# Decoder layer: self-attention, cross-attention and a ternary gated feed-forward network

A Trainium2 kernel in raw Bass, and a series of changes to it. Each change is traced through the code, then its result is given.

The kernel pipelines batches through `run_stages`: pass i does self-attention for batch i, cross-attention for batch i − 1 and the feed-forward part for batch i − 2. Setup multiplies the weights into a score matrix and a value matrix from a ring of five load slots, and ternarises the feed-forward weights. Cross-attention computes 32 score tiles twice, once for maxima (`s1`, `cross_max`) and once for exponentials (`s2`, `exps`); `add_tile` sums the exponentials into four `Psum` slices for `denom`, and `pv` applies them to `keys_t`. The tensor engine writes eight named PSUM banks, scalar and vector read them, gpsimd does reductions and tile sums, and sync issues the printed loads. Counting semaphores order everything, with `at(batch, count)` turning a batch number and a per-batch count into a threshold.

## The inputs

The reference program's inputs, by name, type and shape:

~~~text
x: float32 [16, 256, 512]
ctx_2048: float32 [16, 256, 512]
L0_attn_Wq: float32 [3, 512, 512]
L0_attn_Wk: float32 [3, 512, 512]
L0_attn_Wv: float32 [3, 512, 512]
L0_attn_fc_w: float32 [512, 512]
L0_attn_fc_b: float32 [512]
L0_xattn_gamma: float32 []
L0_ffn_W_up: float32 [2048, 512]
L0_ffn_W_gate: float32 [2048, 512]
L0_ffn_W_down: float32 [512, 2048]
~~~

## The kernel

This version passes the check below. Parts that the changes do not touch are left out, as marked.

~~~python
from contextlib import ExitStack
import concourse.bass as bass
from concourse import mybir
F32 = mybir.dt.float32
F16 = mybir.dt.float16
ACT = mybir.ActivationFunctionType
ALU = mybir.AluOpType
AXX = mybir.AxisListType.X
RMAX = bass.bass_isa.ReduceOp.max
P = 128
EPS_LN = 1e-5
EPS_Q = 1e-8
class Signal:
    def __init__(self, sem, per, by=1):
        self.sem, self.per, self.by = sem, per, by
    def at(self, batch, count):
        return (batch * self.per + count) * self.by
def decoder_layer(nc, x, xT, ctx_n, ctx_t, wq, wk, wv, fcT, fcb, gamma, wu, wg, wd, out):
    B, N, E = x.shape
    H = wq.shape[0]
    F = wu.shape[1]
    KT = E // P
    MT = N // P
    DH = 32
    XH = N // DH
    HG = P // DH
    FT = F // P
    PAIRS = FT // 2
    assert (E, N, XH, PAIRS, H, MT, KT) == (512, 256, 8, 8, 3, 2, 4)
    TOP = 1024.0
    DOWN = 2.0 ** -14
    WTOP = 4096.0
    QS = 64.0
    KTOP = 4096.0
    MROW = 4096.0
    X2S = 32.0
    HS = 2.0 ** -13
    ESC = 1.0 / (DOWN * TOP ** 3 * E ** 0.5)
    ASC = 1.0 / (DOWN * WTOP * H * TOP ** 2)
    XSC = 1.0 / (QS * KTOP * DH ** 0.5)
    DSC = 1.0 / (HS * X2S * X2S)
    BLOCKS = [("G", 0, 0), ("G", 0, 1), ("G", 1, 0), ("G", 1, 1), ("S", 0, 0), ("G", 2, 0), ("G", 2, 1),
              ("S", 1, 0), ("S", 2, 0)] + [("V", h, m) for h in range(H) for m in range(MT)]
    GV = [j for j, b in enumerate(BLOCKS) if b[0] != "S"]
    SB = [j for j, b in enumerate(BLOCKS) if b[0] == "S"]
    NBLK = len(BLOCKS)
    NGV = len(GV)
    TILES = XH * KT
    GT = TILES // MT
    XT = (12, 14)
# ... lines 51 to 57 left out
    with ExitStack() as ctx:
        def sb(name, shape, dt):
            return ctx.enter_context(nc.sbuf_tensor(name, shape, dt))
        def signal(name, per, by=1):
            return Signal(ctx.enter_context(nc.semaphore(name)), per, by)
        bank = {n: ctx.enter_context(nc.psum_tensor("bank_" + n, [P, 512], F32))
                for n in ("L0", "L1", "S0", "S1", "U", "G", "O", "T")}
        L = [bank["L0"], bank["L1"]]
        S = [bank["S0"], bank["S1"]]
        BANK = ([bank["U"], bank["G"]] + L) * 4
        BANK = BANK[:NBLK] + [L[1], L[0]]
        T16 = bank["T"][:, :].bitcast(F16)
        def s1_tiles(i, j):
            if isinstance(i, int) and i == 1:
                late = NBLK - S1_BLOCKS // 2
                return range(2 * (j - late), 2 * (j - late + 1)) if j >= late else range(0)
            return s1_of[j]
        def s1_bank(t):
            return S[1] if t >= S1_BLOCKS else S[t % 2]
        def s2_banks(ffn):
            return [S[0]] if ffn else [S[0], bank["U"], bank["G"]]
        A = sb("score_matrix", [P, 2, H, KT, E], F16)
        Bm = sb("value_matrix", [P, 2, H, KT, E], F16)
        Wu = sb("ternary_up", [P, KT, F], F16)
        Wg = sb("ternary_gate", [P, KT, F], F16)
# ... lines 83 to 138 left out
                wd_place[:, 0:2048], wd_place[:, 2048:4096]]
        raw = [Bm[:, :, :, :, :].rearrange("p s h k e -> p (s h k e)").bitcast(F32), work_b[:, :]]
        stg = work_c[:, :].rearrange("p (c f) -> p c f", c=4)
        consts = signal("consts", 0)
        small_ld = signal("small_ld", 0, 16)
        w_ld = [signal(f"w_ld{n}", 0, 16) for n in range(5)]
        ab_mm = signal("ab_mm", 0)
        ab_ev = signal("ab_ev", 0)
        f_ld = [signal(f"f_ld{n}", 0, 16) for n in range(4)]
        f_abs = signal("f_abs", 0)
        f_tot = signal("f_tot", 0)
        f_mm = signal("f_mm", 0)
        prep = signal("prep", 0)
# ... lines 152 to 192 left out
        nt_mm = signal("nt_mm", MT)
        nm_hi = signal("nm_hi", MT)
        nm_lo = signal("nm_lo", MT)
        nm_st = signal("nm_st", 2 * MT, 16)
        s2_mm = signal("s2_mm", TILES)
        s2_exp = signal("s2_exp", TILES)
        p_add = signal("p_add", TILES)
        pv_mm = signal("pv_mm", 8)
        den_mm = signal("den_mm", MT)
        den_inv = signal("den_inv", 2 * MT)
        o_read = signal("o_read", MT)
        x1_copy = signal("x1_copy", 1)
        y2_rdy = signal("y2_rdy", MT)
# ... lines 206 to 226 left out
        pause, pause_x, pause_c = (sc[:, n:n + 1] for n in (18, 19, 20))
        def run_stages(eng, stage_of):
            flags = lambda i: (i < B, 1 <= i <= B, 2 <= i <= B + 1, i + 1 < B, i >= 3)
            for i in range(3):
                stage_of(i, *flags(i))
            with eng.Fori(3, B - 1) as i:
                stage_of(i, *flags(3))
            for i in range(B - 1, B + 3):
                stage_of(i, *flags(i))
        def exp_tiles(u, ffn):
            return Pe if ffn or u % 2 == 0 else Pe_too
        def add_tile(eng, ops, b, n, ffn):
            v = n % HG
            tiles = exp_tiles(n // HG, ffn)
            eng.wait_ge(s2_exp.sem, s2_exp.at(b, n + 1))
            if n % GT < HG:
                if v == 0:
                    eng.wait_ge(den_mm.sem, den_mm.at(b, n // GT))
                ops.tensor_tensor(Psum[:, v, :], tiles[:, v, :], ones[:, 0:1].to_broadcast([P, E]),
                                  ALU.mult).then_inc(p_add.sem, 1)
            else:
                eng.wait_ge(p_add.sem, p_add.at(b, n - HG + 1))
                ops.tensor_tensor(Psum[:, v, :], Psum[:, v, :], tiles[:, v, :], ALU.add).then_inc(p_add.sem, 1)
        SEQ = [(wq, 0), (wk, 0), (wq, 1), (wk, 1), (wq, 2), (wk, 2), (fcT, None), (wv, 0), (wv, 1), (wv, 2)]
        SLOT = [0, 1, 2, 3, 4, 0, 1, 2, 3, 4]
        LOADS = [1] * 10
        loads_of = lambda n: sum(LOADS[m] for m in range(n + 1) if SLOT[m] == SLOT[n])
        SLOT_READ = {5: KT, 6: KT, 7: 2 * KT, 8: 2 * KT, 9: 3 * KT}
        B_SPLIT = (2, 3, 4)
        F_SUM = (7, 18)
        ring_of = lambda n: ring[SLOT[n]]
        @block.sync
        def _(sp):
            def load_w(n):
                w, h = SEQ[n]
                src = (w[h] if h is not None else w).rearrange("(k p) e -> p k e", p=P)
                if n in SLOT_READ:
                    sp.wait_ge(ab_mm.sem, ab_mm.at(0, SLOT_READ[n]))
                dst = ring_of(n)[:, :].rearrange("p (k e) -> p k e", k=KT)
                for k in range(0, KT, KT // LOADS[n]):
                    rows = slice(k, k + KT // LOADS[n])
                    sp.dma_start(dst[:, rows, :], src[:, rows, :]).then_inc(w_ld[SLOT[n]].sem, 16)
            def load_f(m, c):
                src = [wu, wg, wd][m].rearrange("(k p) f -> p k f", p=P)
                sp.wait_ge(quant.sem, quant.at(0, 4 * (m - 1) + c + 1)) if m else None
                if m < 2:
                    sp.dma_start(stg[:, c, :], src[:, c, :]).then_inc(f_ld[c].sem, 16)
                else:
                    sp.dma_start(stg[:, c, :].rearrange("p (k e) -> p k e", e=E),
                                 src[:, 4 * c:4 * c + 4, :]).then_inc(f_ld[c].sem, 16)
            for n in range(2):
                load_w(n)
            sp.dma_start(stage[:, :].rearrange("p (k n) -> p k n", k=KT),
                         xT[0].rearrange("(k p) n -> p k n", p=P)).then_inc(xT_ld.sem, 16)
            for n in range(2, 4):
                load_w(n)
            for c in range(4):
                load_f(0, c)
            for n in range(4, 10):
                load_w(n)
            sp.dma_start(fcb_b[:, :], fcb.partition_broadcast(P)).then_inc(small_ld.sem, 16)
            sp.dma_start(gam[:, :], gamma.partition_broadcast(P)).then_inc(small_ld.sem, 16)
            for c in range(4):
                load_f(1, c)
            for c in range(4):
                load_f(2, c)
            def stages(i, att, cross, ffn, nxt, last_out):
                b, f = i - 1, i - 2
                if cross:
                    sp.wait_ge(consts.sem, 7)
                    sp.wait_ge(pv_mm.sem, pv_mm.at(b - 1, 8))
                    sp.dma_start(keys_t[:, :, :], ctx_t[b].rearrange("(k p) n -> p k n", p=P)).then_inc(
                        ct_ld.sem, 16)
                if att:
# ... lines 301 to 340 left out
        def _(pool):
            g = nc.gpsimd
            g.memset(ones[:, :], 1.0).then_inc(consts.sem, 1)
            g.memset(mhalf[:, :], -0.5).then_inc(consts.sem, 1)
            g.memset(eps[:, :], EPS_LN).then_inc(consts.sem, 1)
            g.memset(id16[:, :], 0.0).then_inc(consts.sem, 1)
            g.memset(id32[:, :], 0.0).then_inc(consts.sem, 1)
            pool.wait_ge(consts.sem, consts.at(0, 5))
            for t in (id16, id32):
                g.affine_select(out=t[:, :], in_=t[:, :], compare_op=ALU.not_equal, fill=1.0, base=0,
                                pattern=[[-1, P]], channel_multiplier=1).then_inc(consts.sem, 1)
            def all_max(rdy, done, dst, src, b, k=1):
                pool.wait_ge(rdy.sem, rdy.at(b, k))
                if not isinstance(b, int):
                    g.tensor_tensor(pause_c if rdy is am_c_rdy else pause_x, mhalf[:, 0:1], mhalf[:, 0:1],
                                    ALU.add)
                g.partition_all_reduce(dst, src, P, RMAX).then_inc(done.sem, 1)
            def rstd_of(r, b):
                pool.wait_ge(ln_ag[r].sem, ln_ag[r].at(b, MT))
                g.tensor_tensor(ve[r][:, :], mv[r][:, :, 1], eps[:, :], ALU.add).then_inc(ln_ve[r].sem, 1)
                pool.wait_ge(ln_ve[r].sem, ln_ve[r].at(b, 1))
                g.tensor_tensor(rstd[r][:, :], ve[r][:, :], mhalf[:, :], ALU.pow).then_inc(ln_rs[r].sem, 1)
            all_max(am_x_rdy, amr_x_rdy, amr_x, am_x, 0)
            all_max(am_w_rdy, amr_w_rdy, amr_w, am_w, 0, 1)
            all_max(am_w_rdy, amr_w_rdy, amr_w, am_w, 0, 2)
            pool.wait_ge(ab_lo.sem, ab_lo.at(0, 2 * H))
            g.memset(Kst[96:98, :, :], MROW).then_inc(krow.sem, 1)
            pool.wait_ge(krow.sem, krow.at(0, 1))
            pool.wait_ge(small_ld.sem, small_ld.at(0, 2))
            def stages(i, att, cross, ffn, nxt, last_out):
                b, f = i - 1, i - 2
                if last_out:
                    rstd_of(2, i - 3)
                if ffn:
                    rstd_of(1, f)
                if att:
                    all_max(am_c_rdy, amr_c_rdy, amr_c, am_c, i)
                    pool.wait_ge(xn_ld.sem, xn_ld.at(i, 1))
                    g.tensor_tensor(xn[:, :, :], xn[:, :, :],
                                    fcb_b[:, :].rearrange("p (a e) -> p a e", a=1).to_broadcast([P, MT, E]),
                                    ALU.add).then_inc(xb_rdy.sem, 1)
                if nxt and not cross:
                    all_max(am_x_rdy, amr_x_rdy, amr_x, am_x, i + 1)
                for u in range(8):
                    if u == 2 and att:
                        rstd_of(0, i)
                    if u == 5 and nxt and cross:
                        all_max(am_x_rdy, amr_x_rdy, amr_x, am_x, i + 1)
                    if cross and ffn:
                        for v in range(HG):
                            add_tile(pool, g, b, u * HG + v, ffn)
            run_stages(pool, stages)
        @block.scalar
        def _(act):
            a = nc.scalar
            def split_hi(dst, n, h):
                act.wait_ge(sw_rdy.sem, sw_rdy.at(0, n + 1))
                if n:
                    act.wait_ge(ab_lo.sem, ab_lo.at(0, H))
                a.activation(dst[:, 0, h].rearrange("p k e -> p (k e)"), raw[n][:, h * KT * E:(h + 1) * KT * E],
                             ACT.Copy, scale=s_w).then_inc(ab_hi.sem, 1)
            def xT_split_hi(b):
                act.wait_ge(xs_step.sem, xs_step.at(b, 3))
                a.activation(xTs[:, 0].rearrange("p k n -> p (k n)"), stage[:, :], ACT.Copy,
                             scale=s_x).then_inc(xT_hi.sem, 1)
            for t in range(2 * H * KT):
                n, row = t // (H * KT), t % (H * KT)
                act.wait_ge(ab_mm.sem, ab_mm.at(0, t + 1))
                a.activation(raw[n][:, row * E:(row + 1) * E], BANK[t % 4][:, :], ACT.Copy).then_inc(ab_ev.sem, 1)
                if t == H * KT:
# ... lines 411 to 413 left out
            def stages(i, att, cross, ffn, nxt, last_out):
                b, f = i - 1, i - 2
                def weight_hi(h):
                    act.wait_ge(wsc_rdy.sem, wsc_rdy.at(i, h + 1))
                    for m in range(MT):
                        last = a.activation(ws[:, 0, h, m, :], we[:, h % 2, m, :], ACT.Copy,
                                            scale=r4[:, h, m:m + 1])
                    last.then_inc(w_hi.sem, 1)
                for j, (kind, h, m) in enumerate(BLOCKS):
                    if isinstance(i, int) and i == 0 and j in B_SPLIT:
                        split_hi(Bm, 1, B_SPLIT.index(j))
                    if att:
                        act.wait_ge(l_mm.sem, l_mm.at(i, j + 1))
                        if kind == "S":
                            act.wait_ge(bias_rdy.sem, bias_rdy.at(i, h + 1))
                            if h == 2:
                                act.wait_ge(w_lo.sem, w_lo.at(i, 1))
                            for mt in range(MT):
                                last = a.activation(we[:, h % 2, mt, :], BANK[j][:, mt * N:mt * N + N], ACT.Exp,
# ... lines 433 to 435 left out
                        else:
                            dst = (Gs[:, h % 2, 0, 2 * m:2 * m + 2, :].rearrange("p k n -> p (k n)")
                                   if kind == "G" else Vs[:, 0, h, m, :])
                            a.activation(dst, BANK[j][:, :], ACT.Copy, scale=DOWN).then_inc(gv_hi.sem, 1)
                        if j - 1 in SB:
                            weight_hi(SB.index(j - 1))
                    if ffn and j == 10:
                        act.wait_ge(x2_rdy.sem, x2_rdy.at(f, 1))
                        if cross:
                            for grp in range(MT):
                                act.wait_ge(q_st[grp].sem, q_st[grp].at(b, 3 * HG))
                        a.activation(hl[:, 0].rearrange("p m e -> p (m e)"),
                                     x2[:, :, :].rearrange("p m e -> p (m e)"), ACT.Copy,
                                     scale=X2S).then_inc(x2_hi.sem, 1)
                    if cross and j == 10:
                        act.wait_ge(q_lo.sem, q_lo.at(b, 1))
                        a.activation(x1[:, :, :].rearrange("p m e -> p (m e)"),
                                     xn[:, :, :].rearrange("p m e -> p (m e)"), ACT.Copy).then_inc(x1_copy.sem, 1)
                    if att and j == 11:
                        act.wait_ge(cs_step.sem, cs_step.at(i, 3))
                        for grp in range(MT):
                            act.wait_ge(k_st[grp].sem, k_st[grp].at(i - 1, 3 * HG))
                        a.activation(ksplit[:, 0].rearrange("p m e -> p (m e)"), stage[:, :], ACT.Copy,
                                     scale=s_c).then_inc(k_hi.sem, 1)
                    if ffn and j in XT:
                        s = XT.index(j)
                        act.wait_ge(xt_mm.sem, xt_mm.at(f, s + 1))
                        a.activation(x2T[:, s].rearrange("p k n -> p (k n)"), T16, ACT.Copy).then_inc(
                            xt_ev.sem, 1)
                def exps(u, v):
                    n = u * HG + v
                    act.wait_ge(s2_mm.sem, s2_mm.at(b, n + 1))
                    held = HG if ffn else 2 * HG
                    if n >= held:
                        act.wait_ge(p_add.sem, p_add.at(b, n - held + 1))
                    banks = s2_banks(ffn)
                    a.activation(exp_tiles(u, ffn)[:, v, :], banks[n % len(banks)][:, :], ACT.Exp, scale=xsc).then_inc(s2_exp.sem, 1)
                def hidden_hi(u):
                    act.wait_ge(p_rdy.sem, p_rdy.at(f, u + 1))
                    a.activation(hs[:, u % 2, 0].rearrange("p e n -> p (e n)"), th[:, u % 2, :],
                                 ACT.Copy).then_inc(h_hi.sem, 1)
                if nxt and not cross:
                    act.wait_ge(l_mm.sem, l_mm.at(i, NBLK))
                    xT_split_hi(i + 1)
                for u in range(8):
                    if cross:
                        if u == 0:
                            act.wait_ge(xsc_rdy.sem, xsc_rdy.at(b, 1))
                        exps(u, 0)
                    if ffn and u:
# ... lines 486 to 488 left out
                    if ffn:
                        act.wait_ge(u_mm.sem, u_mm.at(f, u + 1))
                        a.activation(th[:, u % 2, :], bank["U"][:, :], ACT.Tanh, scale=half_u).then_inc(
                            th_rdy.sem, 1)
                    if cross:
                        exps(u, 2)
                        exps(u, 3)
                    if u == 2 and att:
                        act.wait_ge(x1_rdy.sem, x1_rdy.at(i, 1))
                        if ffn:
                            act.wait_ge(xt_mm.sem, xt_mm.at(f, 2))
                        a.activation(hl[:, 0].rearrange("p m e -> p (m e)"),
                                     xn[:, :, :].rearrange("p m e -> p (m e)"), ACT.Copy,
# ... lines 502 to 508 left out
        def _(pe):
            t_ = nc.tensor
            pe.wait_ge(consts.sem, consts.at(0, 7))
            def abs_sum(m):
                pe.wait_ge(f_tot.sem, f_tot.at(0, m + 1))
                t_.matmul(bank["O"][:, m:m + 1], ones[:, :], tot[:, m:m + 1], start=True,
                          stop=True).then_inc(f_mm.sem, 1)
            for t in range(2 * H * KT):
                h, et = t // KT % H, t % KT
                if t < H * KT:
                    nl, nr = 2 * h, 2 * h + 1
                else:
                    nl, nr = 7 + h, 6
                if et == 0:
                    for n in (nl, nr):
                        pe.wait_ge(w_ld[SLOT[n]].sem, w_ld[SLOT[n]].at(0, loads_of(n)))
                if t >= 4:
                    pe.wait_ge(ab_ev.sem, ab_ev.at(0, t - 3))
                lhs = ring_of(nl).rearrange("p (k e) -> p k e", k=KT)
                rhs = ring_of(nr).rearrange("p (k e) -> p k e", k=KT)
                for k in range(KT):
                    last = t_.matmul(BANK[t % 4][:, :], lhs[:, k, et * P:(et + 1) * P], rhs[:, k, :],
                                     start=(k == 0), stop=(k == KT - 1))
                last.then_inc(ab_mm.sem, 1)
                if t in F_SUM:
                    abs_sum(F_SUM.index(t))
            def split_products(dst, terms, between=None):
                for n, (lhs, rhs) in enumerate(terms):
                    if between and n == len(terms) // 2:
                        between()
                    last = t_.matmul(dst, lhs, rhs, start=(n == 0), stop=(n == len(terms) - 1))
                return last
            PARTS = ((0, 0), (0, 1), (1, 0))
            def stages(i, att, cross, ffn, nxt, last_out):
                b, f = i - 1, i - 2
                def s1(t):
                    h, qt = t // KT, t % KT
                    if t % GT == 0:
                        grp = t // GT
                        pe.wait_ge(q_st[grp].sem, q_st[grp].at(b, 3 * HG))
                        pe.wait_ge(k_st[grp].sem, k_st[grp].at(b, 3 * HG))
                    if t == 0:
                        pe.wait_ge(s2_exp.sem, s2_exp.at(b - 1, TILES))
                        pe.wait_ge(s1_max.sem, s1_max.at(b - 1, TILES))
                    elif t >= S1_BLOCKS:
                        pe.wait_ge(s1_max.sem, s1_max.at(b, t))
                    elif t >= 2:
                        pe.wait_ge(s1_max.sem, s1_max.at(b, t - 1))
                    t_.matmul(s1_bank(t)[:, :], Qst[0:96, h, qt * P:(qt + 1) * P], Kst[0:96, h, :], start=True,
                              stop=True).then_inc(s1_mm.sem, 1)
                def max_rows(grp):
                    pe.wait_ge(s1_max.sem, s1_max.at(b, GT * (grp + 1)))
                    if ffn:
                        pe.wait_ge(xt_ev.sem, xt_ev.at(f, grp + 1))
                    t_.transpose(bank["T"][0:GT, 0:P], xmx[:, GT * grp:GT * (grp + 1)],
                                 id32[:, :]).then_inc(nt_mm.sem, 1)
                def denom(batch, grp):
                    pe.wait_ge(p_add.sem, p_add.at(batch, (grp + 1) * GT))
                    pe.wait_ge(nm_lo.sem, nm_lo.at(batch, MT))
                    for v in range(HG):
                        last = t_.matmul(bank["T"][v * DH:(v + 1) * DH, :], ones[:, 0:DH], Psum[:, v, :],
                                         start=True, stop=True, skip_group_check=True)
                    last.then_inc(den_mm.sem, 1)
                for j, (kind, h, m) in enumerate(BLOCKS):
                    pend = list(s1_tiles(i, j)) if cross else []
                    def s1_next():
                        if pend:
                            s1(pend.pop(0))
                    if att:
# ... lines 578 to 589 left out
                        elif j < 4:
                            if ffn:
                                pe.wait_ge(y3_rdy.sem, y3_rdy.at(f - 1, MT))
                            pe.wait_ge(y1_rdy.sem, y1_rdy.at(i - 1, MT))
                        elif (j - 4) in SB:
                            pe.wait_ge(e_done.sem, e_done.at(i, SB.index(j - 4) + 1))
# ... lines 596 to 654 left out
                def s2(u, v):
                    n = u * HG + v
                    h, lt = HG * (u // KT) + v, u % KT
                    if n % GT == 0:
                        pe.wait_ge(nm_st.sem, nm_st.at(b, 2 * (n // GT + 1)))
                        pe.wait_ge(krow.sem, krow.at(0, 1))
                    banks = s2_banks(ffn)
                    if n >= len(banks):
                        pe.wait_ge(s2_exp.sem, s2_exp.at(b, n + 1 - len(banks)))
                    if n == 0:
                        pe.wait_ge(s1_max.sem, s1_max.at(b, S1_BLOCKS))
                    t_.matmul(banks[n % len(banks)][:, :], Kst[0:98, h, lt * P:(lt + 1) * P], Qst[0:98, h, :], start=True,
                              stop=True).then_inc(s2_mm.sem, 1)
                def hidden(u, W, dst, done, free):
                    for e in range(2):
                        v = 2 * (dst is bank["G"]) + e
                        if ffn:
                            if e == 0:
                                pe.wait_ge(free.sem, free.at(f, u))
                            cols = slice((2 * u + e) * P, (2 * u + e + 1) * P)
                        for s in range(2):
                            if ffn:
                                for k in range(KT):
                                    last = t_.matmul(dst[:, e * N:(e + 1) * N], W[:, k, cols], x2T[:, s, k, :],
                                                     start=(s == 0 and k == 0), stop=(s == 1 and k == KT - 1))
                                if e == 1 and s == 1:
                                    last.then_inc(done.sem, 1)
                            if cross and s == 0:
                                s2(u, v)
                            if cross and s == 1 and u < S1_SLOTS:
                                s1(S1_BLOCKS + HG * u + v)
                def down(u):
                    pe.wait_ge(h_lo.sem, h_lo.at(f, u + 1))
                    if u == 0:
                        if att:
                            pe.wait_ge(y1_rdy.sem, y1_rdy.at(i, MT))
                        pe.wait_ge(y3_rdy.sem, y3_rdy.at(f - 1, MT))
                    for n in range(MT):
# ... lines 693 to 698 left out
                def pv(u):
                    grp, lt = u // KT, u % KT
                    if u == 0:
                        pe.wait_ge(ct_ld.sem, ct_ld.at(b, 1))
                    if lt == 0:
                        pe.wait_ge(o_read.sem, o_read.at(b, grp))
                    pe.wait_ge(s2_exp.sem, s2_exp.at(b, HG * (u + 1)))
                    for v in range(HG):
                        c0 = grp * P + v * DH
                        last = t_.matmul(bank["O"][v * DH:(v + 1) * DH, :], keys_t[:, lt, c0:c0 + DH],
                                         exp_tiles(u, ffn)[:, v, :],
                                         start=(lt == 0), stop=(lt == KT - 1), skip_group_check=True)
                    last.then_inc(pv_mm.sem, 1)
                if ffn:
                    pe.wait_ge(xt_ev.sem, xt_ev.at(f, 2))
                if cross and not ffn:
                    ahead = len(s2_banks(ffn))
                    for n in range(TILES + ahead):
                        if n < TILES:
                            s2(n // HG, n % HG)
                        if n < HG * S1_SLOTS:
                            s1(S1_BLOCKS + n)
                        if n == HG * S1_SLOTS:
                            max_rows(1)
                        if n >= ahead and (n - ahead) % HG == HG - 1:
                            pv((n - ahead) // HG)
                        if n - ahead == GT - 1:
                            denom(b, 0)
                for u in range(8 if ffn else 0):
                    if u == KT and cross:
                        denom(b, 0)
                    hidden(u, Wu, bank["U"], u_mm, t_rdy)
                    hidden(u, Wg, bank["G"], g_mm, p_rdy)
                    if ffn and u:
                        down(u - 1)
# ... lines 734 to 741 left out
        def _(dve):
            v_ = nc.vector
            steps = [0]
            def step(ins):
                steps[0] += 1
                ins.then_inc(prep.sem, 1)
                dve.wait_ge(prep.sem, prep.at(0, steps[0]))
            def x_absmax(b):
                dve.wait_ge(xT_ld.sem, xT_ld.at(b, 1))
                v_.tensor_reduce(am_x, stage[:, :], AXX, ALU.max, apply_absolute_value=True).then_inc(
                    am_x_rdy.sem, 1)
            def x_scales(b):
                dve.wait_ge(amr_x_rdy.sem, amr_x_rdy.at(b, 1))
                v_.tensor_scalar(amr_x, amr_x, 1e-30, None, ALU.max).then_inc(xs_step.sem, 1)
                dve.wait_ge(xs_step.sem, xs_step.at(b, 1))
                v_.reciprocal(inv_x, amr_x).then_inc(xs_step.sem, 1)
                dve.wait_ge(xs_step.sem, xs_step.at(b, 2))
                v_.tensor_scalar(s_x, inv_x, TOP, None, ALU.mult).then_inc(xs_step.sem, 1)
            def x_scales_back():
                v_.scalar_tensor_tensor(esc, amr_x, amr_x, c_esc, ALU.mult, ALU.mult).then_inc(xs_step.sem, 1)
                v_.tensor_tensor(asc, amr_x, c_asc, ALU.mult).then_inc(xs_step.sem, 1)
            def x_lo(b):
                dve.wait_ge(xT_hi.sem, xT_hi.at(b, 1))
                v_.scalar_tensor_tensor(xTs[:, 1].rearrange("p k n -> p (k n)"), stage[:, :], s_x,
                                        xTs[:, 0].rearrange("p k n -> p (k n)"), ALU.mult,
                                        ALU.subtract).then_inc(xT_lo.sem, 1)
            def matrix_part(n, h):
                dve.wait_ge(ab_ev.sem, ab_ev.at(0, (n * H + h + 1) * KT))
                return v_.tensor_reduce(wmax[:, n, h:h + 1], raw[n][:, h * KT * E:(h + 1) * KT * E], AXX, ALU.max,
                                        apply_absolute_value=True)
            def matrix_max(n):
                for h in range(2 * (1 - n), H):
                    last = matrix_part(n, h)
                step(last)
                v_.tensor_reduce(am_w, wmax[:, n, :], AXX, ALU.max).then_inc(am_w_rdy.sem, 1)
            def matrix_scale(n, back, const):
                dve.wait_ge(amr_w_rdy.sem, amr_w_rdy.at(0, n + 1))
                step(v_.tensor_scalar(amr_w, amr_w, 1e-30, None, ALU.max))
                step(v_.reciprocal(inv_w, amr_w))
                step(v_.tensor_scalar(back, amr_w, const, None, ALU.mult))
                v_.tensor_scalar(s_w, inv_w, TOP, None, ALU.mult).then_inc(sw_rdy.sem, 1)
            def matrix_lo(dst, n, h):
                dve.wait_ge(ab_hi.sem, ab_hi.at(0, n * H + h + 1))
                v_.scalar_tensor_tensor(dst[:, 1, h].rearrange("p k e -> p (k e)"),
                                        raw[n][:, h * KT * E:(h + 1) * KT * E], s_w,
                                        dst[:, 0, h].rearrange("p k e -> p (k e)"), ALU.mult,
                                        ALU.subtract).then_inc(ab_lo.sem, 1)
            def abs_part(m, c):
                dve.wait_ge(f_ld[c].sem, f_ld[c].at(0, m + 1))
                return v_.tensor_reduce(part[:, m, 4 * c:4 * c + 4],
                                        stg[:, c, :].rearrange("p (q e) -> p q e", e=E), AXX, ALU.add,
                                        apply_absolute_value=True)
            def abs_total(m):
                v_.tensor_reduce(tot[:, m:m + 1], part[:, m, :], AXX, ALU.add).then_inc(f_tot.sem, 1)
            def threshold(m):
                dve.wait_ge(f_mm.sem, f_mm.at(0, m + 1))
                step(v_.tensor_scalar(mean_w[:, m:m + 1], bank["O"][:, m:m + 1], 1.0 / (E * F), EPS_Q, ALU.mult,
                                      ALU.add))
                step(v_.tensor_scalar(thr[:, m:m + 1], mean_w[:, m:m + 1], 0.5, None, ALU.mult))
                step(v_.tensor_scalar(nthr[:, m:m + 1], mean_w[:, m:m + 1], -0.5, None, ALU.mult))
            def quantize(m, c):
                W = [Wu, Wg, Wd][m]
                dst = W[:, c, :] if m < 2 else W[:, 4 * c:4 * c + 4, :].rearrange("p k e -> p (k e)")
                step(v_.tensor_scalar(dst, stg[:, c, :], nthr[:, m:m + 1], None, ALU.is_lt))
                v_.scalar_tensor_tensor(dst, stg[:, c, :], thr[:, m:m + 1], dst, ALU.is_gt,
                                        ALU.subtract).then_inc(quant.sem, 1)
            def ln_stats(r, b, src, m):
                v_.bn_stats(bst[r][:, m, :], src[:, m, :]).then_inc(ln_st[r].sem, 1)
                if m == MT - 1:
                    dve.wait_ge(ln_st[r].sem, ln_st[r].at(b, MT))
                    v_.memset(pause, 0.0)
                    for n in range(MT):
                        v_.bn_aggr(mv[r][:, n, :], bst[r][:, n, :]).then_inc(ln_ag[r].sem, 1)
            def ln_apply(r, b, dst, src):
                dve.wait_ge(ln_rs[r].sem, ln_rs[r].at(b, 1))
                for m in range(MT):
                    last = v_.tensor_scalar(dst[:, m, :], src[:, m, :], mv[r][:, m, 0:1], rstd[r][:, m:m + 1],
                                            ALU.subtract, ALU.mult)
                return last
# ... lines 821 to 840 left out
            matrix_max(1)
            dve.wait_ge(small_ld.sem, small_ld.at(0, 2))
            def beside_first(j):
                if j == 0:
# ... lines 845 to 858 left out
            def stages(i, att, cross, ffn, nxt, last_out):
                b, f = i - 1, i - 2
                def weight_scale(h):
                    dve.wait_ge(e_done.sem, e_done.at(i, h + 1))
                    v_.reciprocal(rs[:, h, :], sm[:, h, :]).then_inc(sum_inv.sem, 1)
                    dve.wait_ge(sum_inv.sem, sum_inv.at(i, h + 1))
                    v_.tensor_scalar(r4[:, h, :], rs[:, h, :], WTOP, None, ALU.mult).then_inc(wsc_rdy.sem, 1)
                def weight_lo(h):
                    dve.wait_ge(w_hi.sem, w_hi.at(i, h + 1))
                    for m in range(MT):
                        last = v_.scalar_tensor_tensor(ws[:, 1, h, m, :], we[:, h % 2, m, :], r4[:, h, m:m + 1],
                                                       ws[:, 0, h, m, :], ALU.mult, ALU.subtract)
                    last.then_inc(w_lo.sem, 1)
                def cross_max(t):
                    dve.wait_ge(s1_mm.sem, s1_mm.at(b, t + 1))
                    v_.tensor_reduce(xmx[:, t:t + 1], s1_bank(t)[:, :], AXX, ALU.max).then_inc(s1_max.sem, 1)
                def neg_max(grp):
                    dve.wait_ge(nt_mm.sem, nt_mm.at(b, grp + 1))
                    dve.wait_ge(nm_st.sem, nm_st.at(b - 1, 2 * MT))
                    v_.tensor_scalar(nm[:, grp, 0, :], bank["T"][0:GT, 0:P], -1.0 / MROW, None,
                                     ALU.mult).then_inc(nm_hi.sem, 1)
                    dve.wait_ge(nm_hi.sem, nm_hi.at(b, grp + 1))
                    v_.scalar_tensor_tensor(nm[:, grp, 1, :], bank["T"][0:GT, 0:P], -1.0 / MROW,
                                            nm[:, grp, 0, :], ALU.mult, ALU.subtract).then_inc(nm_lo.sem, 1)
                def cross_inv(batch, grp, half):
                    cols = slice(half * E // 2, (half + 1) * E // 2)
                    dve.wait_ge(den_mm.sem, den_mm.at(batch, grp + 1))
                    v_.reciprocal(den[:, cols], bank["T"][:, cols]).then_inc(den_inv.sem, 1)
                def cross_out(batch, grp):
                    dve.wait_ge(den_inv.sem, den_inv.at(batch, 2 * (grp + 1)))
                    dve.wait_ge(pv_mm.sem, pv_mm.at(batch, KT * (grp + 1)))
                    v_.tensor_tensor(den, bank["O"][:, :], den, ALU.mult).then_inc(o_read.sem, 1)
                    dve.wait_ge(o_read.sem, o_read.at(batch, grp + 1))
                    if grp == 0:
                        dve.wait_ge(x1_copy.sem, x1_copy.at(batch, 1))
                    v_.scalar_tensor_tensor(x1[:, grp, :], den, gam[:, 0:1], x1[:, grp, :], ALU.mult,
                                            ALU.add).then_inc(y2_rdy.sem, 1)
                for j, (kind, h, m) in enumerate(BLOCKS):
                    if cross:
                        for t in s1_tiles(i, j)[:1]:
                            cross_max(t)
                    if att:
                        bk = BANK[j]
                        if kind == "S":
                            dve.wait_ge(l_mm.sem, l_mm.at(i, j + 1))
                            v_.tensor_reduce(cm[:, h, :], bk[:, :].rearrange("p (m n) -> p m n", m=MT), AXX,
                                             ALU.max).then_inc(cmax.sem, 1)
                            dve.wait_ge(cmax.sem, cmax.at(i, h + 1))
                            v_.tensor_scalar(nb[:, h, :], cm[:, h, :], esc, -1.0, ALU.mult,
# ... lines 908 to 968 left out
                if att:
                    dve.wait_ge(xb_rdy.sem, xb_rdy.at(i, 1))
                    for n in range(MT):
                        dve.wait_ge(l_mm.sem, l_mm.at(i, NBLK + n + 1))
                        v_.scalar_tensor_tensor(xn[:, n, :], BANK[NBLK + n][:, :], asc, xn[:, n, :], ALU.mult,
                                                ALU.add).then_inc(y1_rdy.sem, 1)
                if nxt and not cross:
                    dve.wait_ge(y1_rdy.sem, y1_rdy.at(i, MT))
                    x_scales_back()
                def pair_t(u):
                    dve.wait_ge(th_rdy.sem, th_rdy.at(f, u + 1))
                    v_.scalar_tensor_tensor(th[:, u % 2, :], th[:, u % 2, :], 1.0, bank["U"][:, :], ALU.add,
                                            ALU.mult).then_inc(t_rdy.sem, 1)
                def pair_lo(u):
                    dve.wait_ge(h_hi.sem, h_hi.at(f, u + 1))
                    v_.tensor_tensor(hs[:, u % 2, 1].rearrange("p e n -> p (e n)"), th[:, u % 2, :],
                                     hs[:, u % 2, 0].rearrange("p e n -> p (e n)"),
                                     ALU.subtract).then_inc(h_lo.sem, 1)
                def pair_p(u):
                    dve.wait_ge(g_mm.sem, g_mm.at(f, u + 1))
                    dve.wait_ge(t_rdy.sem, t_rdy.at(f, u + 1))
                    v_.scalar_tensor_tensor(th[:, u % 2, :], th[:, u % 2, :], HS / 2, bank["G"][:, :], ALU.mult,
                                            ALU.mult).then_inc(p_rdy.sem, 1)
                for u in range(8):
                    def maxes(*tiles):
                        if cross and u < S1_SLOTS:
                            for v in tiles:
                                cross_max(S1_BLOCKS + HG * u + v)
                    if cross and not ffn:
                        if u == KT:
                            cross_inv(b, 0, 0)
                            cross_inv(b, 0, 1)
                            cross_out(b, 0)
                        for v in range(HG):
                            add_tile(dve, v_, b, u * HG + v, ffn)
                            maxes(v)
                    else:
                        maxes(0, 1)
                    if u == KT and cross and ffn:
                        cross_inv(b, 0, 0)
                    if ffn and u:
                        pair_lo(u - 1)
                    if ffn:
                        pair_t(u)
                    if u == KT and cross and ffn:
                        cross_inv(b, 0, 1)
                        cross_out(b, 0)
                    if ffn:
                        maxes(2, 3)
                    if ffn:
                        pair_p(u)
                    if u < MT and att:
                        dve.wait_ge(y1_rdy.sem, y1_rdy.at(i, MT))
                        ln_stats(0, i, xn, u)
                    if u == 2 and att:
# ... lines 1024 to 1037 left out
                if ffn:
                    pair_lo(PAIRS - 1)
                    dve.wait_ge(dn_mm.sem, dn_mm.at(f, PAIRS))
                    for n in range(MT):
                        v_.scalar_tensor_tensor(x2[:, n, :], L[n][:, :], gd, x2[:, n, :], ALU.mult,
                                                ALU.add).then_inc(y3_rdy.sem, 1)
                    dve.wait_ge(y3_rdy.sem, y3_rdy.at(f, MT))
            run_stages(dve, stages)
def kernel(x, ctx_2048, L0_attn_Wq, L0_attn_Wk, L0_attn_Wv, L0_attn_fc_w, L0_attn_fc_b, L0_xattn_gamma,
# ... lines 1047 to 1061 left out
    args = [nc.dram_tensor("in_" + n, a.shape, mybir.dt.from_np(a.dtype), kind="ExternalInput").ap()
            for n, a in arrays.items()]
    result = nc.dram_tensor("result", x.shape, F32, kind="ExternalOutput").ap()
# ... lines 1065 to 1068 left out
~~~

## The check

Each version is built for the chip and then run in the instruction-level simulator with its race detector on. The run must end, and the outputs must be finite and agree with the reference within bounds. A version can fail by a data race (a PSUM bank conflict among them), a semaphore race, a deadlock, NaN or inf, wrong values, a read of memory that it has not written, or a refusal by the build. The simulator fills memory that was never written with NaN and refuses most reads of bytes that still belong to an earlier tile.

## Change 1, to the kernel above

~~~diff
--- before.py
+++ after.py
@@ -72,8 +72,11 @@
                 late = NBLK - S1_BLOCKS // 2
                 return range(2 * (j - late), 2 * (j - late + 1)) if j >= late else range(0)
             return s1_of[j]
-        def s1_bank(t):
-            return S[1] if t >= S1_BLOCKS else S[t % 2]
+        def s1_banks(t, ffn):
+            return S if t < S1_BLOCKS else [S[1]] if ffn else L + [S[1]]
+        def s1_bank(t, ffn):
+            banks = s1_banks(t, ffn)
+            return banks[(t if t < S1_BLOCKS else t - S1_BLOCKS) % len(banks)]
         def s2_banks(ffn):
             return [S[0]] if ffn else [S[0], bank["U"], bank["G"]]
         A = sb("score_matrix", [P, 2, H, KT, E], F16)
@@ -142,6 +145,7 @@
         consts = signal("consts", 0)
         small_ld = signal("small_ld", 0, 16)
         w_ld = [signal(f"w_ld{n}", 0, 16) for n in range(5)]
+        row_ld = [signal(f"row_ld{k}", 0, 16) for k in range(4)]
         ab_mm = signal("ab_mm", 0)
         ab_ev = signal("ab_ev", 0)
         f_ld = [signal(f"f_ld{n}", 0, 16) for n in range(4)]
@@ -249,8 +253,7 @@
                 ops.tensor_tensor(Psum[:, v, :], Psum[:, v, :], tiles[:, v, :], ALU.add).then_inc(p_add.sem, 1)
         SEQ = [(wq, 0), (wk, 0), (wq, 1), (wk, 1), (wq, 2), (wk, 2), (fcT, None), (wv, 0), (wv, 1), (wv, 2)]
         SLOT = [0, 1, 2, 3, 4, 0, 1, 2, 3, 4]
-        LOADS = [1] * 10
-        loads_of = lambda n: sum(LOADS[m] for m in range(n + 1) if SLOT[m] == SLOT[n])
+        whole_loads = lambda n: SLOT[2:n + 1].count(SLOT[n])
         SLOT_READ = {5: KT, 6: KT, 7: 2 * KT, 8: 2 * KT, 9: 3 * KT}
         B_SPLIT = (2, 3, 4)
         F_SUM = (7, 18)
@@ -262,10 +265,8 @@
                 src = (w[h] if h is not None else w).rearrange("(k p) e -> p k e", p=P)
                 if n in SLOT_READ:
                     sp.wait_ge(ab_mm.sem, ab_mm.at(0, SLOT_READ[n]))
-                dst = ring_of(n)[:, :].rearrange("p (k e) -> p k e", k=KT)
-                for k in range(0, KT, KT // LOADS[n]):
-                    rows = slice(k, k + KT // LOADS[n])
-                    sp.dma_start(dst[:, rows, :], src[:, rows, :]).then_inc(w_ld[SLOT[n]].sem, 16)
+                sp.dma_start(ring_of(n)[:, :].rearrange("p (k e) -> p k e", k=KT), src).then_inc(
+                    w_ld[SLOT[n]].sem, 16)
             def load_f(m, c):
                 src = [wu, wg, wd][m].rearrange("(k p) f -> p k f", p=P)
                 sp.wait_ge(quant.sem, quant.at(0, 4 * (m - 1) + c + 1)) if m else None
@@ -274,8 +275,10 @@
                 else:
                     sp.dma_start(stg[:, c, :].rearrange("p (k e) -> p k e", e=E),
                                  src[:, 4 * c:4 * c + 4, :]).then_inc(f_ld[c].sem, 16)
-            for n in range(2):
-                load_w(n)
+            for k in range(KT):
+                for n in range(2):
+                    sp.dma_start(ring_of(n)[:, k * E:(k + 1) * E],
+                                 SEQ[n][0][0, k * P:(k + 1) * P, :]).then_inc(row_ld[k].sem, 16)
             sp.dma_start(stage[:, :].rearrange("p (k n) -> p k n", k=KT),
                          xT[0].rearrange("(k p) n -> p k n", p=P)).then_inc(xT_ld.sem, 16)
             for n in range(2, 4):
@@ -386,7 +389,7 @@
                         rstd_of(0, i)
                     if u == 5 and nxt and cross:
                         all_max(am_x_rdy, amr_x_rdy, amr_x, am_x, i + 1)
-                    if cross and ffn:
+                    if cross and (ffn or u < S1_SLOTS):
                         for v in range(HG):
                             add_tile(pool, g, b, u * HG + v, ffn)
             run_stages(pool, stages)
@@ -519,14 +522,16 @@
                     nl, nr = 2 * h, 2 * h + 1
                 else:
                     nl, nr = 7 + h, 6
-                if et == 0:
+                if t and et == 0:
                     for n in (nl, nr):
-                        pe.wait_ge(w_ld[SLOT[n]].sem, w_ld[SLOT[n]].at(0, loads_of(n)))
+                        pe.wait_ge(w_ld[SLOT[n]].sem, w_ld[SLOT[n]].at(0, whole_loads(n)))
                 if t >= 4:
                     pe.wait_ge(ab_ev.sem, ab_ev.at(0, t - 3))
                 lhs = ring_of(nl).rearrange("p (k e) -> p k e", k=KT)
                 rhs = ring_of(nr).rearrange("p (k e) -> p k e", k=KT)
                 for k in range(KT):
+                    if t == 0:
+                        pe.wait_ge(row_ld[k].sem, row_ld[k].at(0, 2))
                     last = t_.matmul(BANK[t % 4][:, :], lhs[:, k, et * P:(et + 1) * P], rhs[:, k, :],
                                      start=(k == 0), stop=(k == KT - 1))
                 last.then_inc(ab_mm.sem, 1)
@@ -550,11 +555,13 @@
                     if t == 0:
                         pe.wait_ge(s2_exp.sem, s2_exp.at(b - 1, TILES))
                         pe.wait_ge(s1_max.sem, s1_max.at(b - 1, TILES))
-                    elif t >= S1_BLOCKS:
-                        pe.wait_ge(s1_max.sem, s1_max.at(b, t))
-                    elif t >= 2:
-                        pe.wait_ge(s1_max.sem, s1_max.at(b, t - 1))
-                    t_.matmul(s1_bank(t)[:, :], Qst[0:96, h, qt * P:(qt + 1) * P], Kst[0:96, h, :], start=True,
+                    else:
+                        turns = len(s1_banks(t, ffn))
+                        if t >= turns:
+                            pe.wait_ge(s1_max.sem, s1_max.at(b, t + 1 - turns))
+                        if t == S1_BLOCKS and att and not ffn:
+                            pe.wait_ge(y1_rdy.sem, y1_rdy.at(i, MT))
+                    t_.matmul(s1_bank(t, ffn)[:, :], Qst[0:96, h, qt * P:(qt + 1) * P], Kst[0:96, h, :], start=True,
                               stop=True).then_inc(s1_mm.sem, 1)
                 def max_rows(grp):
                     pe.wait_ge(s1_max.sem, s1_max.at(b, GT * (grp + 1)))
@@ -871,7 +878,7 @@
                     last.then_inc(w_lo.sem, 1)
                 def cross_max(t):
                     dve.wait_ge(s1_mm.sem, s1_mm.at(b, t + 1))
-                    v_.tensor_reduce(xmx[:, t:t + 1], s1_bank(t)[:, :], AXX, ALU.max).then_inc(s1_max.sem, 1)
+                    v_.tensor_reduce(xmx[:, t:t + 1], s1_bank(t, ffn)[:, :], AXX, ALU.max).then_inc(s1_max.sem, 1)
                 def neg_max(grp):
                     dve.wait_ge(nt_mm.sem, nt_mm.at(b, grp + 1))
                     dve.wait_ge(nm_st.sem, nm_st.at(b - 1, 2 * MT))
@@ -1000,7 +1007,8 @@
                             cross_inv(b, 0, 1)
                             cross_out(b, 0)
                         for v in range(HG):
-                            add_tile(dve, v_, b, u * HG + v, ffn)
+                            if u >= S1_SLOTS:
+                                add_tile(dve, v_, b, u * HG + v, ffn)
                             maxes(v)
                     else:
                         maxes(0, 1)
~~~

Passes without ffn rotate late `s1` tiles over `L` and `S[1]` and give the `add_tile` calls with `u < S1_SLOTS` to gpsimd, and the first two weights load by rows on `row_ld`. Two things are to be checked: whether each `p_add` count identifies the tiles already added when two engines increment it, and whether each `L` bank's previous contents have been read before `s1` overwrites it.

Only pass i = 1 has `cross` without `ffn`, so b = 0. Let c be `HG * S1_SLOTS`: gpsimd adds tiles 0 to c − 1, vector the others, and both increment `p_add`. `max_rows(1)` stands at n = c and must precede `s2` of tile 16, which awaits the second half's `nm_st`; c is therefore a multiple of four below 16. Vector's tile c takes the `else` branch and waits for c − 3. Gpsimd's first c − 3 tiles satisfy that, and vector's increment then makes c − 2.

Vector's tile c + 1 waits for exactly c − 2. Gpsimd's tile c − 3 can supply it, and so can vector's own tile c. In the second case vector updates `Psum[:, 1, :]` while gpsimd's update of that slice is outstanding. The count does not identify the tiles: a semaphore race, harmful on a chip too.

For the banks, `y1_rdy.at(i, MT)` is 4, after vector has read `L[1]` and `L[0]`. With three turns, `s1_max.at(b, t + 1 - turns)` frees each later tile's bank. That place holds.

Verdict: it fails with a semaphore race.

Result: the version failed with a semaphore race.

~~~text
SemaphoreRace: DVE (I-7590) waits for semaphore $170 p_add >= 10, which can be met by Pool (I-593) (incremented it to 10) and also by DVE (I-7587) (incremented it to 13): on hardware the wait may pass after either.
~~~

## Change 2, to the kernel above

~~~diff
--- before.py
+++ after.py
@@ -257,15 +257,15 @@
         ring_of = lambda n: ring[SLOT[n]]
         @block.sync
         def _(sp):
+            sp.dma_start(fcb_b[:, :], fcb.partition_broadcast(P)).then_inc(small_ld.sem, 16)
+            sp.dma_start(gam[:, :], gamma.partition_broadcast(P)).then_inc(small_ld.sem, 16)
             def load_w(n):
                 w, h = SEQ[n]
                 src = (w[h] if h is not None else w).rearrange("(k p) e -> p k e", p=P)
                 if n in SLOT_READ:
                     sp.wait_ge(ab_mm.sem, ab_mm.at(0, SLOT_READ[n]))
-                dst = ring_of(n)[:, :].rearrange("p (k e) -> p k e", k=KT)
-                for k in range(0, KT, KT // LOADS[n]):
-                    rows = slice(k, k + KT // LOADS[n])
-                    sp.dma_start(dst[:, rows, :], src[:, rows, :]).then_inc(w_ld[SLOT[n]].sem, 16)
+                sp.dma_start(ring_of(n)[:, :].rearrange("p (k e) -> p k e", k=KT), src).then_inc(
+                    w_ld[SLOT[n]].sem, 16)
             def load_f(m, c):
                 src = [wu, wg, wd][m].rearrange("(k p) f -> p k f", p=P)
                 sp.wait_ge(quant.sem, quant.at(0, 4 * (m - 1) + c + 1)) if m else None
~~~

The sync engine issues loads of `fcb_b` and `gam` at its start, keeping the later pair, and `load_w` moves each matrix with one `dma_start`. Two things are to be checked: whether every write to `fcb_b` and `gam` is ordered against readers that wait for `small_ld.at(0, 2)`, and whether the `w_ld` increments still match the counts that `loads_of` gives.

Sync issues the new pair before `load_w(0)` and the later pair after `load_w(9)`, which awaits 12 on `ab_mm` and so follows `w_ld[0]` reaching 16. These transfers span 128 partitions, hence 16 DMA engines. The Trainium skill, "DMA: Bandwidth & Descriptors", says an engine's semaphore increment lands after all its earlier writes, so the first pair has landed before the later pair is issued.

`load_f(1, c)` follows the later pair. `abs_part(1, c)` awaits `f_ld[c]` at two loads and fills `part[:, 1, :]`, which `abs_total(1)` sums; the tensor engine awaits that in `abs_sum(1)` after t = 18. Thus `ab_ev` reaches 24 only after the later pair has landed. `matrix_max(1)` awaits 24 before vector's `small_ld` wait, and its `am_w_rdy` precedes gpsimd's. At both waits `small_ld` is 64, so no reader meets a write.

`LOADS` is ten ones, so the old loop also issued one transfer. Each load adds 16; `loads_of` gives 1 for n = 0 to 4 and 2 for 5 to 9, which matches.

Verdict: it passes the check.

Result: the version passed the check.

## Change 3, to the kernel above

~~~diff
--- before.py
+++ after.py
@@ -72,8 +72,11 @@
                 late = NBLK - S1_BLOCKS // 2
                 return range(2 * (j - late), 2 * (j - late + 1)) if j >= late else range(0)
             return s1_of[j]
-        def s1_bank(t):
-            return S[1] if t >= S1_BLOCKS else S[t % 2]
+        def s1_banks(t, ffn):
+            return S if t < S1_BLOCKS else [S[1]] if ffn else L + [S[1]]
+        def s1_bank(t, ffn):
+            banks = s1_banks(t, ffn)
+            return banks[(t if t < S1_BLOCKS else t - S1_BLOCKS) % len(banks)]
         def s2_banks(ffn):
             return [S[0]] if ffn else [S[0], bank["U"], bank["G"]]
         A = sb("score_matrix", [P, 2, H, KT, E], F16)
@@ -196,7 +199,7 @@
         nm_st = signal("nm_st", 2 * MT, 16)
         s2_mm = signal("s2_mm", TILES)
         s2_exp = signal("s2_exp", TILES)
-        p_add = signal("p_add", TILES)
+        p_add = [signal(f"p_add{k}", TILES // 2) for k in range(2)]
         pv_mm = signal("pv_mm", 8)
         den_mm = signal("den_mm", MT)
         den_inv = signal("den_inv", 2 * MT)
@@ -238,15 +241,16 @@
         def add_tile(eng, ops, b, n, ffn):
             v = n % HG
             tiles = exp_tiles(n // HG, ffn)
+            added = p_add[n % 2]
             eng.wait_ge(s2_exp.sem, s2_exp.at(b, n + 1))
             if n % GT < HG:
-                if v == 0:
+                if v < 2:
                     eng.wait_ge(den_mm.sem, den_mm.at(b, n // GT))
                 ops.tensor_tensor(Psum[:, v, :], tiles[:, v, :], ones[:, 0:1].to_broadcast([P, E]),
-                                  ALU.mult).then_inc(p_add.sem, 1)
+                                  ALU.mult).then_inc(added.sem, 1)
             else:
-                eng.wait_ge(p_add.sem, p_add.at(b, n - HG + 1))
-                ops.tensor_tensor(Psum[:, v, :], Psum[:, v, :], tiles[:, v, :], ALU.add).then_inc(p_add.sem, 1)
+                eng.wait_ge(added.sem, added.at(b, (n - HG) // 2 + 1))
+                ops.tensor_tensor(Psum[:, v, :], Psum[:, v, :], tiles[:, v, :], ALU.add).then_inc(added.sem, 1)
         SEQ = [(wq, 0), (wk, 0), (wq, 1), (wk, 1), (wq, 2), (wk, 2), (fcT, None), (wv, 0), (wv, 1), (wv, 2)]
         SLOT = [0, 1, 2, 3, 4, 0, 1, 2, 3, 4]
         LOADS = [1] * 10
@@ -386,8 +390,8 @@
                         rstd_of(0, i)
                     if u == 5 and nxt and cross:
                         all_max(am_x_rdy, amr_x_rdy, amr_x, am_x, i + 1)
-                    if cross and ffn:
-                        for v in range(HG):
+                    if cross:
+                        for v in range(0, HG, 1 if ffn else 2):
                             add_tile(pool, g, b, u * HG + v, ffn)
             run_stages(pool, stages)
         @block.scalar
@@ -467,7 +471,8 @@
                     act.wait_ge(s2_mm.sem, s2_mm.at(b, n + 1))
                     held = HG if ffn else 2 * HG
                     if n >= held:
-                        act.wait_ge(p_add.sem, p_add.at(b, n - held + 1))
+                        added = p_add[n % 2]
+                        act.wait_ge(added.sem, added.at(b, (n - held) // 2 + 1))
                     banks = s2_banks(ffn)
                     a.activation(exp_tiles(u, ffn)[:, v, :], banks[n % len(banks)][:, :], ACT.Exp, scale=xsc).then_inc(s2_exp.sem, 1)
                 def hidden_hi(u):
@@ -550,11 +555,13 @@
                     if t == 0:
                         pe.wait_ge(s2_exp.sem, s2_exp.at(b - 1, TILES))
                         pe.wait_ge(s1_max.sem, s1_max.at(b - 1, TILES))
-                    elif t >= S1_BLOCKS:
-                        pe.wait_ge(s1_max.sem, s1_max.at(b, t))
-                    elif t >= 2:
-                        pe.wait_ge(s1_max.sem, s1_max.at(b, t - 1))
-                    t_.matmul(s1_bank(t)[:, :], Qst[0:96, h, qt * P:(qt + 1) * P], Kst[0:96, h, :], start=True,
+                    else:
+                        turns = len(s1_banks(t, ffn))
+                        if t >= turns:
+                            pe.wait_ge(s1_max.sem, s1_max.at(b, t + 1 - turns))
+                        if t == S1_BLOCKS and att and not ffn:
+                            pe.wait_ge(y1_rdy.sem, y1_rdy.at(i, MT))
+                    t_.matmul(s1_bank(t, ffn)[:, :], Qst[0:96, h, qt * P:(qt + 1) * P], Kst[0:96, h, :], start=True,
                               stop=True).then_inc(s1_mm.sem, 1)
                 def max_rows(grp):
                     pe.wait_ge(s1_max.sem, s1_max.at(b, GT * (grp + 1)))
@@ -563,7 +570,8 @@
                     t_.transpose(bank["T"][0:GT, 0:P], xmx[:, GT * grp:GT * (grp + 1)],
                                  id32[:, :]).then_inc(nt_mm.sem, 1)
                 def denom(batch, grp):
-                    pe.wait_ge(p_add.sem, p_add.at(batch, (grp + 1) * GT))
+                    for added in p_add:
+                        pe.wait_ge(added.sem, added.at(batch, (grp + 1) * GT // 2))
                     pe.wait_ge(nm_lo.sem, nm_lo.at(batch, MT))
                     for v in range(HG):
                         last = t_.matmul(bank["T"][v * DH:(v + 1) * DH, :], ones[:, 0:DH], Psum[:, v, :],
@@ -871,7 +879,7 @@
                     last.then_inc(w_lo.sem, 1)
                 def cross_max(t):
                     dve.wait_ge(s1_mm.sem, s1_mm.at(b, t + 1))
-                    v_.tensor_reduce(xmx[:, t:t + 1], s1_bank(t)[:, :], AXX, ALU.max).then_inc(s1_max.sem, 1)
+                    v_.tensor_reduce(xmx[:, t:t + 1], s1_bank(t, ffn)[:, :], AXX, ALU.max).then_inc(s1_max.sem, 1)
                 def neg_max(grp):
                     dve.wait_ge(nt_mm.sem, nt_mm.at(b, grp + 1))
                     dve.wait_ge(nm_st.sem, nm_st.at(b - 1, 2 * MT))
@@ -1000,7 +1008,8 @@
                             cross_inv(b, 0, 1)
                             cross_out(b, 0)
                         for v in range(HG):
-                            add_tile(dve, v_, b, u * HG + v, ffn)
+                            if v % 2:
+                                add_tile(dve, v_, b, u * HG + v, ffn)
                             maxes(v)
                     else:
                         maxes(0, 1)
~~~

`p_add` becomes two semaphores by tile parity, passes without ffn split `add_tile` between gpsimd (even) and vector (odd), and their late `s1` tiles rotate over `L` and `S[1]`. Two things are to be checked: whether the per-parity counts order every access to `Psum` and the exp tiles, and whether `y1_rdy` and `s1_max` free each bank before `s1` writes it.

With `HG` = 4, n and v share parity. In pass 1, the only `cross` pass without `ffn`, gpsimd alone increments `p_add[0]` and vector alone `p_add[1]`; with `ffn`, gpsimd increments both. Count m // 2 + 1 therefore proves tile m added. Tile n awaits tile n − 4, the previous writer of its `Psum` slice, and `exps` awaits tile n − `held`, the slot's previous occupant. In pass 1 `pv(u)` is issued at n = 4u + 6, before the `s2` of tile 4u + 8 that `exps` awaits; matmuls complete in program order (the Trainium skill, "TensorE: Matmul & The Clock Gate"). `v < 2` makes both engines await `den_mm` before restarting sums, and `denom` awaits 8 or 16 on each semaphore, every tile. All accesses are ordered.

At `t == S1_BLOCKS`, `y1_rdy` of 4 shows vector has read `L[1]` and `L[0]`. The next two tiles take `L[1]` and `S[1]`; the latter awaits `S1_BLOCKS` maxima, so its early tile is read. Later tiles await the maximum three back, the bank's previous user. `max_rows(1)` makes the tensor engine await all 32 maxima before the next pass writes `L` again. Every bank is free.

Verdict: it passes the check.

Result: the version passed the check.

## Change 4, on top of change 3

~~~diff
--- before.py
+++ after.py
@@ -253,22 +253,22 @@
                 ops.tensor_tensor(Psum[:, v, :], Psum[:, v, :], tiles[:, v, :], ALU.add).then_inc(added.sem, 1)
         SEQ = [(wq, 0), (wk, 0), (wq, 1), (wk, 1), (wq, 2), (wk, 2), (fcT, None), (wv, 0), (wv, 1), (wv, 2)]
         SLOT = [0, 1, 2, 3, 4, 0, 1, 2, 3, 4]
-        LOADS = [1] * 10
-        loads_of = lambda n: sum(LOADS[m] for m in range(n + 1) if SLOT[m] == SLOT[n])
+        LOADS = [KT, KT] + [1] * 8
+        loads_before = lambda n: sum(LOADS[m] for m in range(n) if SLOT[m] == SLOT[n])
         SLOT_READ = {5: KT, 6: KT, 7: 2 * KT, 8: 2 * KT, 9: 3 * KT}
         B_SPLIT = (2, 3, 4)
         F_SUM = (7, 18)
         ring_of = lambda n: ring[SLOT[n]]
         @block.sync
         def _(sp):
-            def load_w(n):
+            def load_w(n, pieces=None):
                 w, h = SEQ[n]
                 src = (w[h] if h is not None else w).rearrange("(k p) e -> p k e", p=P)
                 if n in SLOT_READ:
                     sp.wait_ge(ab_mm.sem, ab_mm.at(0, SLOT_READ[n]))
                 dst = ring_of(n)[:, :].rearrange("p (k e) -> p k e", k=KT)
-                for k in range(0, KT, KT // LOADS[n]):
-                    rows = slice(k, k + KT // LOADS[n])
+                for k in pieces or range(LOADS[n]):
+                    rows = slice(k * KT // LOADS[n], (k + 1) * KT // LOADS[n])
                     sp.dma_start(dst[:, rows, :], src[:, rows, :]).then_inc(w_ld[SLOT[n]].sem, 16)
             def load_f(m, c):
                 src = [wu, wg, wd][m].rearrange("(k p) f -> p k f", p=P)
@@ -278,8 +278,9 @@
                 else:
                     sp.dma_start(stg[:, c, :].rearrange("p (k e) -> p k e", e=E),
                                  src[:, 4 * c:4 * c + 4, :]).then_inc(f_ld[c].sem, 16)
-            for n in range(2):
-                load_w(n)
+            for k in range(KT):
+                load_w(0, [k])
+                load_w(1, [k])
             sp.dma_start(stage[:, :].rearrange("p (k n) -> p k n", k=KT),
                          xT[0].rearrange("(k p) n -> p k n", p=P)).then_inc(xT_ld.sem, 16)
             for n in range(2, 4):
@@ -524,14 +525,14 @@
                     nl, nr = 2 * h, 2 * h + 1
                 else:
                     nl, nr = 7 + h, 6
-                if et == 0:
-                    for n in (nl, nr):
-                        pe.wait_ge(w_ld[SLOT[n]].sem, w_ld[SLOT[n]].at(0, loads_of(n)))
                 if t >= 4:
                     pe.wait_ge(ab_ev.sem, ab_ev.at(0, t - 3))
                 lhs = ring_of(nl).rearrange("p (k e) -> p k e", k=KT)
                 rhs = ring_of(nr).rearrange("p (k e) -> p k e", k=KT)
                 for k in range(KT):
+                    for n in (nl, nr):
+                        if et == 0 and k < LOADS[n]:
+                            pe.wait_ge(w_ld[SLOT[n]].sem, w_ld[SLOT[n]].at(0, loads_before(n) + k + 1))
                     last = t_.matmul(BANK[t % 4][:, :], lhs[:, k, et * P:(et + 1) * P], rhs[:, k, :],
                                      start=(k == 0), stop=(k == KT - 1))
                 last.then_inc(ab_mm.sem, 1)
~~~

The first two weights are loaded in `KT` alternating pieces on `w_ld[0]` and `w_ld[1]`, and the tensor engine waits for each piece just before the matmul that reads it. Two things are to be checked: whether `w_ld` reaching `k + 1` loads proves that piece `k` has landed while later pieces are in flight, and whether `loads_before` gives the right count whenever a ring slot is reused.

The start of sync now issues `load_w(0, [k])` and `load_w(1, [k])` for k = 0 to 3 with no wait between them. Four transfers therefore share `w_ld[0]`, each adding 16, for a total of 64. Each spans 128 partitions and runs on 16 DMA engines that post +1 independently. At t = 0 the tensor engine awaits 16 before its k = 0 matmul, then 32, 48 and 64.

Four engines that finish all four pieces early already make 16 while twelve engines still owe parts of piece 0. The Trainium skill, "DMA: Bandwidth & Descriptors", states this of transfers in flight on one semaphore: the threshold can pass before the earlier one has landed. The wait for 16 on `w_ld[0]` is thus a semaphore race, and on a chip the matmul could read weights that have not arrived.

`loads_before(5)` is 4, so the reused slot 0 awaits five loads, 80, the full sum; slot 1 likewise. Slots 2 to 4 await 1, then 2. Those counts are right, but the first piece's wait already fails.

Verdict: it fails with a semaphore race.

Result: the version failed with a semaphore race.

~~~text
SemaphoreRace: PE (I-2375) waits for semaphore $102 w_ld0 >= 16, which can be met by SP (I-52) (incremented it to 16) and also by SP (I-58) (incremented it to 64): on hardware the wait may pass after either.
~~~

## Change 5, on top of change 2

~~~diff
--- before.py
+++ after.py
@@ -284,8 +284,6 @@
                 load_f(0, c)
             for n in range(4, 10):
                 load_w(n)
-            sp.dma_start(fcb_b[:, :], fcb.partition_broadcast(P)).then_inc(small_ld.sem, 16)
-            sp.dma_start(gam[:, :], gamma.partition_broadcast(P)).then_inc(small_ld.sem, 16)
             for c in range(4):
                 load_f(1, c)
             for c in range(4):
@@ -521,7 +519,7 @@
                     nl, nr = 7 + h, 6
                 if et == 0:
                     for n in (nl, nr):
-                        pe.wait_ge(w_ld[SLOT[n]].sem, w_ld[SLOT[n]].at(0, loads_of(n)))
+                        pe.wait_ge(w_ld[SLOT[n]].sem, w_ld[SLOT[n]].at(0, SLOT[:n + 1].count(SLOT[n])))
                 if t >= 4:
                     pe.wait_ge(ab_ev.sem, ab_ev.at(0, t - 3))
                 lhs = ring_of(nl).rearrange("p (k e) -> p k e", k=KT)
@@ -705,26 +703,12 @@
                     pe.wait_ge(s2_exp.sem, s2_exp.at(b, HG * (u + 1)))
                     for v in range(HG):
                         c0 = grp * P + v * DH
-                        last = t_.matmul(bank["O"][v * DH:(v + 1) * DH, :], keys_t[:, lt, c0:c0 + DH],
-                                         exp_tiles(u, ffn)[:, v, :],
+                        last = t_.matmul(bank["O"][v * DH:(v + 1) * DH, :], keys_t[:, lt, c0:c0 + DH], Pe[:, v, :],
                                          start=(lt == 0), stop=(lt == KT - 1), skip_group_check=True)
                     last.then_inc(pv_mm.sem, 1)
                 if ffn:
                     pe.wait_ge(xt_ev.sem, xt_ev.at(f, 2))
-                if cross and not ffn:
-                    ahead = len(s2_banks(ffn))
-                    for n in range(TILES + ahead):
-                        if n < TILES:
-                            s2(n // HG, n % HG)
-                        if n < HG * S1_SLOTS:
-                            s1(S1_BLOCKS + n)
-                        if n == HG * S1_SLOTS:
-                            max_rows(1)
-                        if n >= ahead and (n - ahead) % HG == HG - 1:
-                            pv((n - ahead) // HG)
-                        if n - ahead == GT - 1:
-                            denom(b, 0)
-                for u in range(8 if ffn else 0):
+                for u in range(8):
                     if u == KT and cross:
                         denom(b, 0)
                     hidden(u, Wu, bank["U"], u_mm, t_rdy)
@@ -994,27 +978,17 @@
                         if cross and u < S1_SLOTS:
                             for v in tiles:
                                 cross_max(S1_BLOCKS + HG * u + v)
-                    if cross and not ffn:
-                        if u == KT:
-                            cross_inv(b, 0, 0)
-                            cross_inv(b, 0, 1)
-                            cross_out(b, 0)
-                        for v in range(HG):
-                            add_tile(dve, v_, b, u * HG + v, ffn)
-                            maxes(v)
-                    else:
-                        maxes(0, 1)
-                    if u == KT and cross and ffn:
+                    maxes(0, 1)
+                    if u == KT and cross:
                         cross_inv(b, 0, 0)
                     if ffn and u:
                         pair_lo(u - 1)
                     if ffn:
                         pair_t(u)
-                    if u == KT and cross and ffn:
+                    if u == KT and cross:
                         cross_inv(b, 0, 1)
                         cross_out(b, 0)
-                    if ffn:
-                        maxes(2, 3)
+                    maxes(2, 3)
                     if ffn:
                         pair_p(u)
                     if u < MT and att:
~~~

The later `fcb_b` and `gam` loads go, `SLOT` counts replace `loads_of`, `pv` reads `Pe`, and cross passes without ffn use the common tensor and vector loops. Two things are to be checked: whether some engine still runs `add_tile` for every tile in those passes, so that `p_add` reaches what `denom` awaits, and whether `pv` reads the buffer that `exps` wrote for each `u`.

Gpsimd calls `add_tile` under `if cross and ffn:`. Vector's call stood in the branch `if cross and not ffn:`, which the diff deletes. Pass 1 has `cross` with b = 0 but no `ffn`, which begins at i = 2, so nobody adds its tiles and `p_add` stays 0. `exps` still sets `held` to `2 * HG` = 8 there: tiles 0 to 7 proceed, and tile 8 waits for `p_add` to reach 1. The tensor engine rotates three banks, so `s2` for n = 11 awaits 9 on `s2_exp`, which stops at 8.

Gpsimd's next adds belong to batch 1, whose tile 0 awaits `s2_exp.at(1, 1)` = 33. Scalar waits for `p_add`, `p_add` for gpsimd, gpsimd for `s2_exp`, and `s2_exp` for scalar. The circle closes in a deadlock, and the 16 that `denom` awaits never comes.

In that pass `exps` writes `Pe_too` for odd u while `pv` now always reads `Pe`, a second fault giving wrong values. Outputs are compared only after a run that ends, so the deadlock is met first.

Verdict: it deadlocks.

Result: the version deadlocked.

~~~text
DeadlockException: Deadlock detected!
simulate(): machine quiescent with 57 timeline(s) still parked — deadlock:
  core 0 I-1287: parked on SemWait { wait: SyncWait { sync_type: semaphore, id: 166, ant_name: Some("p_add"), wait_mode: sem_ge_imm, wait_value: Some(1), wait_reg: None }, receive_overhead_ns: 8 }
  core 0 I-1289: parked on DeviceAcquire { device: Engine { engine: Activation, component: WAIT_STAGE }, role: OTHER, parts: DeviceParts { mask: 65535, mode: 0 } }
  core 0 I-168: parked on SemWait { wait: SyncWait { sync_type: semaphore, id: 161, ant_name: Some("nm_hi"), wait_mode: sem_ge_imm, wait_value: Some(2), wait_reg: None }, receive_overhead_ns: 0 }
  core 0 I-3193: parked on DeviceAcquire { device: Engine { engine: PE, component: WAIT_STAGE }, role: OTHER, parts: DeviceParts { mask: 65535, mode: 0 } }
[cut]
~~~
